# Two cross-attention layers with mixture-of-experts feed-forward and LoRA expert blocks

A Trainium2 kernel in raw Bass, and a series of changes to it. Each change is traced through the code, then its result is given.

The kernel runs two transformer layers over eight 128-token tiles kept in `x`: a cross-attention with gated experts, then a second cross-attention followed by a dense block with routed LoRA experts. Float32 operands are split into `hi` and `lo` float32r parts, and `three` lists the three products that `mm_group` sums in a PSUM bank. Each engine has a `Queue` whose `did` attaches one increment to an instruction and returns the token that other queues pass to `wait`. `Ring` hands out buffers in turn together with the token of their last reader, and `Landing` adds one DMA semaphore per buffer. Each phase has its own SBUF scope; the printed ends of the second and third phases call `fence()` before the scope is closed, so all queues wait for the four compute queues before the bytes are reused.

## The inputs

The reference program's inputs, by name, type and shape:

~~~text
x: float32 [8, 128, 512]
ctx_4096: float32 [8, 128, 512]
L0_xattn_Wq: float32 [512, 512]
L0_xattn_bq: float32 [512]
L0_xattn_Wk: float32 [512, 128]
L0_xattn_bk: float32 [128]
L0_xattn_Wv: float32 [512, 128]
L0_xattn_bv: float32 [128]
L0_xattn_Wo: float32 [512, 512]
L0_xattn_bo: float32 [512]
L0_ffn_gate_w: float32 [16, 512]
L0_ffn_bias: float32 [16]
L0_ffn_Wg: float32 [16, 256, 512]
L0_ffn_Wu: float32 [16, 256, 512]
L0_ffn_Wd: float32 [16, 512, 256]
L0_ffn_Sg: float32 [256, 512]
L0_ffn_Su: float32 [256, 512]
L0_ffn_Sd: float32 [512, 256]
L1_xattn_Wq: float32 [512, 4096]
L1_xattn_Wk: float32 [512, 512]
L1_xattn_Wv: float32 [512, 512]
L1_xattn_Wo: float32 [4096, 512]
L1_ffn_weight: float32 [512, 512]
L1_ffn_lora_A: float32 [8, 512, 16]
L1_ffn_lora_B: float32 [8, 16, 512]
L1_ffn_gw1: float32 [32, 512]
L1_ffn_gb1: float32 [32]
L1_ffn_ln_gamma: float32 [32]
L1_ffn_ln_beta: float32 [32]
L1_ffn_gw2: float32 [8, 32]
L1_ffn_gb2: float32 [8]
~~~

## The kernel

This version passes the check below. Parts that the changes do not touch are left out, as marked.

~~~python
from contextlib import ExitStack
import concourse.bass as bass
from concourse import mybir
F32 = mybir.dt.float32
F32R = mybir.dt.float32r
U32 = mybir.dt.uint32
ALU = mybir.AluOpType
ACT = mybir.ActivationFunctionType
AX = mybir.AxisListType
P = 128
B = 8
D = 512
KT = D // P
HB = B // 2
HT = HB * P
LN_EPS = 1e-5
H0, KV0, HD0 = 32, 8, 16
G0 = H0 // KV0
E0, TOP0, I0 = 16, 4, 256
IT = I0 // P
H1, KV1 = 32, 4
UH = 4
UNITS = H1 // UH
SCALE0 = 0.25
SCALE1 = float(P) ** -0.5
E1, TOP1, R1 = 8, 2, 16
G1 = 4 * E1
SMALL = P + G1
CAPACITY = int(3.0 * B * P / E1)
C_ID, C_SEL, C_ONES, C_MASK, C_IOTA, C_EPS = 0, 128, 640, 768, 772, 788
CONST = 789
class Queue:
    def __init__(self, eng, sem):
        self.eng, self.sem, self.count, self.seen = eng, sem, 0, {}
    def wait(self, *tokens):
        for t in tokens:
            if t is None:
                continue
            sem, value = t
            if self.seen.get(sem.name, 0) < value:
                self.eng.wait_ge(sem, value)
                self.seen[sem.name] = value
    def did(self, ins):
        self.count += 1
        ins.then_inc(self.sem, 1)
        return (self.sem, self.count)
    def last(self):
        return (self.sem, self.count)
class Ring:
    def __init__(self, bufs):
        self.bufs, self.reader, self.at = bufs, [None] * len(bufs), 0
        self.taken = [False] * len(bufs)
    def take(self):
        i = self.at % len(self.bufs)
        self.at += 1
        assert not self.taken[i], "taken before its last reader is known"
        self.taken[i] = True
        return i, self.bufs[i], self.reader[i]
    def release(self, i, token):
        self.reader[i], self.taken[i] = token, False
class Landing(Ring):
    def __init__(self, bufs, sems):
        super().__init__(bufs)
        self.sems, self.fills = sems, [0] * len(bufs)
    def filled(self, i, ins):
        self.fills[i] += 1
        ins.then_inc(self.sems[i], 16)
        return (self.sems[i], 16 * self.fills[i])
def three(hi_lo_a, hi_lo_b):
    (ah, al), (bh, bl) = hi_lo_a, hi_lo_b
    return (ah, bh), (ah, bl), (al, bh)
def layers_kernel(nc, A, out):
    with ExitStack() as whole:
        scope = [whole]
        def sb(name, shape, dt=F32):
            return scope[-1].enter_context(nc.sbuf_tensor(name, shape, dt))
        def pair(name, shape):
            return sb(name + "_hi", shape, F32R), sb(name + "_lo", shape, F32R)
        def sem(name):
            return whole.enter_context(nc.semaphore(name))
        pe = Queue(nc.tensor, sem("pe_done"))
        act = Queue(nc.scalar, sem("act_done"))
        dve = Queue(nc.vector, sem("dve_done"))
        pool = Queue(nc.gpsimd, sem("pool_done"))
        sp = Queue(nc.sync, sem("sp_unused"))
        def load(dst, src, sem_):
            nc.sync.dma_start(dst, src).then_inc(sem_, 16)
            return (sem_, 16)
        def loaded(name, dst, src):
            return load(dst, src, sem("ld_" + name))
        def split(hi, lo, src, ready, free=None, hi_on=None):
            if hi_on is pool:
                pool.wait(*ready, free)
                t = pool.did(nc.gpsimd.tensor_copy(hi, src))
            else:
                act.wait(*ready, free)
                t = act.did(nc.scalar.activation(hi, src, ACT.Copy))
            dve.wait(t, *ready, free)
            return dve.did(nc.vector.tensor_tensor(lo, src, hi.bitcast(F32), ALU.subtract))
        def mm_group(dst, pairs, mark=True):
            pairs = list(pairs)
            for n, (a, b) in enumerate(pairs):
                ins = nc.tensor.matmul(dst, a, b, start=(n == 0), stop=(n == len(pairs) - 1))
            return pe.did(ins) if mark else None
        def fence():
            tokens = [q.last() for q in (pe, act, dve, pool) if q.count]
            for q in (pe, act, dve, pool, sp):
                q.wait(*tokens)
        bank = [whole.enter_context(nc.psum_tensor(f"bank{i}", [P, 512], F32)) for i in range(8)]
        x = sb("x", [P, B, D])
        x_ready = [None] * B
        xnA = pair("xnA", [P, KT, HT])
        consts = sb("consts", [P, CONST])
        ident = consts[:, C_ID:C_ID + P]
        ones = consts[:, C_ONES:C_ONES + P]
        eps = consts[:, C_EPS:C_EPS + 1]
        iota = consts[:, C_IOTA:C_IOTA + 16]
        stats = sb("stats", [P, B, 6])
        moments = sb("moments", [P, B, 2])
        rstd = sb("rstd", [P, B])
        xn = [sb(f"xn{i}", [P, D]) for i in range(2)]
        xn_ring = Ring(xn)
        t_const = loaded("consts", consts[:, :], A["consts"])
        s_x = [sem(f"ld_x{b}") for b in range(B)]
        def layer_norm(tiles, dest, banks, dest_free=None):
            b0 = tiles[0]
            for b in tiles:
# ... lines 128 to 130 left out
                t = dve.did(nc.vector.bn_aggr(moments[:, b, :], stats[:, b, :]))
            act.wait(t, t_const)
            r = rstd[:, b0:b0 + len(tiles)]
            t = act.did(nc.scalar.activation(r, moments[:, b0:b0 + len(tiles), 1], ACT.Sqrt, bias=eps))
            dve.wait(t)
            t_r = dve.did(nc.vector.reciprocal(r, r))
            for n, b in enumerate(tiles):
# ... lines 138 to 141 left out
                j, ps, ps_free = banks.take()
                pe.wait(t, t_const, ps_free)
                for k in range(KT):
                    ins = nc.tensor.transpose(ps[:, k * P:(k + 1) * P], buf[:, k * P:(k + 1) * P], ident)
# ... lines 146 to 150 left out
                banks.release(j, t)
            return t
        with ExitStack() as phase:
            scope.append(phase)
# ... lines 155 to 158 left out
            wo = pair("wo0", [P, KT, D])
            sel = sb("sel", [P, KT, P], F32R)
            qT = pair("q0T", [P, KT, HT])
            kT = pair("k0T", [P, HT])
            kd = [pair(f"k0d{i}", [P, KT, G0, P]) for i in range(2)]
            v = sb("v0", [P, HB, P])
            vp = [pair(f"v0p{i}", [P, KV0, P]) for i in range(2)]
            bq = sb("bq0", [P, KT])
            bk = sb("bk0", [P, 1])
            bv = sb("bv0", [P, P])
            bo = sb("bo0", [P, D])
            ctxT_raw = sb("ctx0_raw", [P, KT, HT])
            PR = 4
            pr = sb("p0", [P, PR, G0, P])
            sx = sb("sx0", [P, PR, 4, G0])
            pT = [pair(f"p0T{i}", [P, HT]) for i in range(2)]
            aT = pair("a0T", [P, G0 * P])
            small_raw = pr[:, 0:2, :, :]
            mask = consts[:, C_MASK:C_MASK + G0]
            s_ctx = sem("ld_ctx0")
            for b in range(HB):
                x_ready[b] = load(x[:, b, :], A["x"][b], s_x[b])
            t_wq = loaded("wq0", w_raw[:, :, :], A["wq0"])
            nc.sync.dma_start(ctxT_raw[:, :, :], A["ctxT"][0]).then_inc(s_ctx, 16)
            t_ctx = (s_ctx, 16)
            t_kv = loaded("wkv0", small_raw, A["wkv0"])
            t_bq = loaded("bq0", bq[:, :], A["bq0"])
            t_bk = loaded("bk0", bk[:, :], A["bk0"])
            t_bv = loaded("bv0", bv[:, :], A["bv0"].broadcast_to([P, P]))
            t_bo = loaded("bo0", bo[:, :], A["bo0"].broadcast_to([P, D]))
            for b in range(HB, B):
                x_ready[b] = load(x[:, b, :], A["x"][b], s_x[b])
            t_zero = []
            for hi, lo in vp:
                for half_ in (hi, lo):
                    t_zero.append(pool.did(nc.gpsimd.memset(half_[:, :, :].bitcast(F32), 0.0)))
            dve.wait(t_const)
            t_sel = dve.did(nc.vector.tensor_copy(
                sel[:, :, :], consts[:, C_SEL:C_SEL + KT * P].rearrange("p (m c) -> p m c", m=KT)))
            banks = Ring(bank[0:4])
            s_ring, t_ring = Ring(bank[0:3]), Ring(bank[3:5])
            o_ring, y_ring = Ring(bank[5:6]), Ring(bank[6:8])
            t_w = {}
            for k in range(KT):
                t_w["q"] = split(wq[0][:, k, :], wq[1][:, k, :], w_raw[:, k, :], [t_wq])
            sp.wait(t_w["q"])
            t_wo = loaded("wo0", w_raw[:, :, :], A["wo0"])
            for n in range(2):
                t_w["kv"] = split(wkv[0][:, n], wkv[1][:, n], small_raw[:, n], [t_kv])
            qT_free = kT_free = v_free = xn_free = ctx_free = aT_free = None
            pr_ring, pT_ring, kd_ring, vp_ring = Ring(range(PR)), Ring(pT), Ring(kd), Ring(vp)
            for half in range(2):
                t_xn = layer_norm(range(half * HB, half * HB + HB), xnA, banks, xn_free)
                for k in range(KT):
                    t_c = split(ctxT[0][:, k, :], ctxT[1][:, k, :], ctxT_raw[:, k, :], [t_ctx], ctx_free)
                if half == 0:
                    pr_ring.release(0, t_w["kv"])
                    pr_ring.release(1, t_w["kv"])
                    sp.wait(t_c)
                    nc.sync.dma_start(ctxT_raw[:, :, :], A["ctxT"][1]).then_inc(s_ctx, 16)
                    t_ctx = (s_ctx, 32)
                for b in range(half * HB, half * HB + HB):
                    pool.wait(t_xn, t_bo)
                    x_ready[b] = pool.did(nc.gpsimd.tensor_tensor(x[:, b, :], x[:, b, :], bo[:, :], ALU.add))
                j, ps, free = banks.take()
                pe.wait(free, t_c, t_w["kv"])
                t = mm_group(ps[:, :], [q for k in range(KT) for q in three(
                    (wkv[0][:, 0, k, :], wkv[1][:, 0, k, :]), (ctxT[0][:, k, :], ctxT[1][:, k, :]))])
# ... lines 227 to 268 left out
                def keys_repeat(b):
                    st = row.setdefault(b, {})
                    j, ps, free = y_ring.take()
                    pe.wait(free, t_k, t_sel)
                    cols = slice(b * P, (b + 1) * P)
                    for m in range(KT):
                        t = mm_group(ps[:, m * P:(m + 1) * P], [(sel[:, m, :], kT[0][:, cols]),
                                                                (sel[:, m, :], kT[1][:, cols])])
                    st["rep"] = (j, ps, t)
                    st["kd"] = kd_ring.take()
# ... lines 279 to 291 left out
                def values_spread(b):
                    st = row[b]
                    w, buf, free = st["vp"] = vp_ring.take()
                    dst = [bass.AP(tensor=q.tensor, offset=q.offset, ap=[list(q.ap[0]), [P + HD0, KV0], [1, HD0]])
                           for q in (h[:, :, :].rearrange("p a c -> p (a c)") for h in buf)]
                    act.wait(*t_zero)
                    st["t_v"] = split(dst[0], dst[1], v[:, b, :].rearrange("p (a d) -> p a d", a=KV0), [t_v], free)
                def scores(i):
                    b, kv = units[i]
                    rows, m = slice(64 * (kv % 2), 64 * (kv % 2) + 64), kv // 2
                    kb = row[b]["kd"][1]
                    sj, ps, free = s_ring.take()
                    pe.wait(free, t_q, row[b]["t_kd"])
                    t = mm_group(ps[:, :], three(
                        tuple(q[rows, m, b * P:(b + 1) * P] for q in qT),
                        tuple(k[rows, m, :, :] for k in kb)))
                    if kv == KV0 - 1:
                        kd_ring.release(row[b]["kd"][0], t)
                    state[i] = {"s": (sj, ps, t)}
                def softmax_max(i):
                    st = state[i]
                    sj, ps, t = st["s"]
                    j, _, free = st["pr"] = pr_ring.take()
                    dve.wait(t)
                    t = dve.did(nc.vector.tensor_reduce(sx[:, j, 0, :], ps[:, :].rearrange("p (h k) -> p h k", h=G0),
                                                        AX.X, ALU.max))
                    dve.wait(t)
                    st["nb"] = dve.did(nc.vector.tensor_scalar(sx[:, j, 1, :], sx[:, j, 0, :], -SCALE0, None, ALU.mult))
                def softmax_exp(i):
                    st = state[i]
                    sj, ps, _ = st["s"]
                    j, _, free = st["pr"]
                    act.wait(st["nb"], free)
                    for g in range(G0):
                        t = act.did(nc.scalar.activation(
                            pr[:, j, g, :], ps[:, g * P:(g + 1) * P], ACT.Exp,
                            bias=sx[:, j, 1, g:g + 1], scale=SCALE0, accum_out=sx[:, j, 2, g:g + 1]))
                    s_ring.release(sj, t)
                    st["e"] = t
                def softmax_norm(i):
                    st = state[i]
                    j = st["pr"][0]
                    dve.wait(st["e"])
                    t = dve.did(nc.vector.reciprocal(sx[:, j, 3, :], sx[:, j, 2, :]))
                    pool.wait(t, st["e"])
                    for g in range(G0):
                        t = pool.did(nc.gpsimd.tensor_scalar(pr[:, j, g, :], pr[:, j, g, :], sx[:, j, 3, g:g + 1],
                                                             1.0, ALU.mult, ALU.mult))
                    st["p"] = t
                def turn(i):
                    st = state[i]
                    j = st["pr"][0]
                    tj, ps, free = t_ring.take()
                    pe.wait(free, st["p"], t_const)
                    for g in range(G0):
                        ins = nc.tensor.transpose(ps[:, g * P:(g + 1) * P], pr[:, j, g, :], ident)
                    t = pe.did(ins)
                    pr_ring.release(j, t)
                    pj, buf, free = pT_ring.take()
                    t = split(buf[0][:, :], buf[1][:, :], ps[:, :], [t], free)
                    t_ring.release(tj, t)
                    st["pT"] = (pj, buf, t)
# ... lines 354 to 372 left out
                def project_out(b):
                    nonlocal aT_free
                    yj, yps, yfree = y_ring.take()
                    pe.wait(yfree, row[b]["a"], t_w["o"])
                    t = mm_group(yps[:, :], [q for g in range(G0) for q in three(
                        (aT[0][:, g * P:(g + 1) * P], aT[1][:, g * P:(g + 1) * P]),
                        (wo[0][:, g, :], wo[1][:, g, :]))])
                    aT_free = t
                    tile = half * HB + b
                    dve.wait(t, x_ready[tile])
                    t = dve.did(nc.vector.tensor_tensor(x[:, tile, :], yps[:, :], x[:, tile, :], ALU.add))
                    x_ready[tile] = t
                    y_ring.release(yj, t)
# ... lines 386 to 389 left out
                LAG_T, LAG_A = 2, 3
# ... lines 391 to 420 left out
        with ExitStack() as phase:
# ... lines 422 to 424 left out
            CH = 512
# ... lines 426 to 447 left out
            def fetch(e):
                i, buf, free = land.take()
                sp.wait(free)
                fetched[e] = (i, buf, land.filled(i, nc.sync.dma_start(
                    buf[:, :, :, :], A["wffn"][e])))
# ... lines 453 to 456 left out
                def piece(a, c):
                    def go():
                        t = split(dst[0][:, a, c, :], dst[1][:, a, c, :], buf[:, a, c, :], [t_in], free)
                        ready[e][2] = t
                        if (a, c) == (2, 1):
                            land.release(i, t)
                            if e + 2 <= E0:
                                fetch(e + 2)
                    return go
                chunks.extend((e, piece(a, c)) for a in range(3) for c in range(2))
            def background(n):
                for _ in range(min(n, len(chunks))):
                    chunks.pop(0)[1]()
# ... lines 470 to 485 left out
                        def wcol(part, k):
                            return w[part][:, a, k // 2, (k % 2) * I0 + it * P:(k % 2) * I0 + (it + 1) * P]
# ... lines 488 to 525 left out
            def top(src, mx_, idx, idxf, onehot, k, n_exp, t):
# ... lines 527 to 533 left out
                t = dve.did(nc.vector.tensor_copy(idxf[:, :, :], idx[:, :, 0:k]))
                dve.wait(t, t_const)
                return dve.did(nc.vector.tensor_tensor(
                    onehot[:, :, :, :], idxf[:, :, :].unsqueeze(3).broadcast_to([P, B, k, n_exp]),
# ... lines 538 to 556 left out
            t = dve.did(nc.vector.tensor_tensor(cw[:, :, :], cw[:, :, :], sc[:, :, :], ALU.mult))
            t2 = dve.did(nc.vector.tensor_reduce(ssum[:, :], mx[:, :, 0:TOP0], AX.X, ALU.add))
            dve.wait(t2)
            t2 = dve.did(nc.vector.tensor_scalar(ssum[:, :], ssum[:, :], 1e-20, None, ALU.add))
            dve.wait(t2)
            t2 = dve.did(nc.vector.reciprocal(ssum[:, :], ssum[:, :]))
            dve.wait(t2)
            t_cw = dve.did(nc.vector.tensor_tensor(
                cw[:, :, :], cw[:, :, :], ssum[:, :].unsqueeze(2).broadcast_to([P, B, E0]), ALU.mult))
# ... lines 566 to 578 left out
            output(*before)
            fence()
            scope.pop()
        with ExitStack() as phase:
            scope.append(phase)
            kT = pair("k1T", [P, KV1, 2, HT])
            v = pair("v1", [P, 2, HB, D])
            head = [pair(f"w1q{i}", [P, KT, P]) for i in range(4)]
            outw = [pair(f"w1o{i}", [P, D]) for i in range(2 * UH)]
            raw = [sb(f"w1_raw{i}", [P, D]) for i in range(2)]
            qT = [pair(f"q1T{i}", [P, UH, HT]) for i in range(2)]
            pr = [sb(f"p1_{i}", [P, UH, 2 * P]) for i in range(2)]
            pT = pair("p1T", [P, 2, UH * P])
            aT = pair("a1T", [P, UH * P])
            mx = [sb(f"mx1_{i}", [P, 4 * UH]) for i in range(4)]
            land = Landing(raw, [sem(f"ld_w1{i}") for i in range(2)])
            head_ring, out_ring = Ring(head), Ring(outw)
            s_ring = Ring(bank[0:4])
            t_ring, o_ring, y_ring = Ring(bank[4:5]), Ring(bank[5:6]), Ring(bank[6:8])
            pr_ring = Ring(pr)
            q_free = [None, None]
            pT_free = [None, None]
            aT_free = None
            xn_free = None
            kv_free = None
            def step_weights(u, b):
                n = UH * u + b + UH + 2
                w = [("wq1", n, head_ring)] if n < H1 else []
                if b >= 2 and u + 1 < UNITS:
                    w += [("wo1", UH * (u + 1) + 2 * (b - 2) + h, out_ring) for h in range(2)]
                return w
            stream = []
            for half in range(2):
                stream += [("wk1", g, head_ring) for g in range(KV1)]
                stream += [("wv1", k, out_ring) for k in range(KT)]
                stream += [("wq1", h, head_ring) for h in range(UH)]
                stream += [("wo1", h, out_ring) for h in range(UH)]
                stream += [("wq1", UH + n, head_ring) for n in range(2)]
                for u in range(UNITS):
                    for b in range(HB):
                        stream += step_weights(u, b)
            loads, splits = list(stream), []
            have = {"head": [], "out": []}
            def fetch():
                if loads:
                    name, n, ring = loads.pop(0)
                    i, buf, free = land.take()
                    sp.wait(free)
                    t = land.filled(i, nc.sync.dma_start(buf[:, :], A[name][n]))
                    splits.append((ring, i, buf, t))
            def weight():
                if not splits:
                    return
                ring, i, buf, t_in = splits.pop(0)
                j, dst, free = ring.take()
                if ring is head_ring:
                    hi, lo = (q[:, :, :].rearrange("p k c -> p (k c)") for q in dst)
                else:
                    hi, lo = (q[:, :] for q in dst)
                t = split(hi, lo, buf[:, :], [t_in], free)
                land.release(i, t)
                have["head" if ring is head_ring else "out"].append((j, dst, t))
                fetch()
            for _ in raw:
                fetch()
            def project(w, t_w_, src, t_src, dst, dst_free, ring=s_ring):
                sj, ps, free = ring.take()
                pe.wait(free, t_w_, *t_src)
                t = mm_group(ps[:, :], [q for k in range(KT) for q in three(
                    (w[0][:, k, :], w[1][:, k, :]), (src[0][:, k, :], src[1][:, k, :]))])
                t2 = split(dst[0], dst[1], ps[:, :], [t], dst_free)
                ring.release(sj, t2)
                return t, t2
            s_ctx = [sem(f"ld_ctx1{i}") for i in range(2)]
            n_ctx = [0, 0]
            for half in range(2):
# ... lines 655 to 662 left out
                for _ in range(KV1):
                    weight()
                wk = have["head"]
                have["head"] = []
# ... lines 667 to 669 left out
                for _ in range(KT):
                    weight()
                wv = have["out"]
                have["out"] = []
                def value_tiles(part, src, t_src):
                    for b in range(HB):
                        cols = slice(b * P, (b + 1) * P)
                        sj, ps, free = s_ring.take()
                        pe.wait(free, *t_src, *[w[2] for w in wv])
                        t = mm_group(ps[:, :], [q for k in range(KT) for q in three(
                            (src[0][:, k, cols], src[1][:, k, cols]), (wv[k][1][0][:, :], wv[k][1][1][:, :]))])
                        t2 = split(v[0][:, part, b, :], v[1][:, part, b, :], ps[:, :], [t], kv_free)
                        s_ring.release(sj, t2)
                    return t, t2
                t_cfree, _ = value_tiles(0, ctxT, [t_c])
                q_free[1] = t_cfree
                t_xn = layer_norm(range(half * HB, half * HB + HB), xnA, y_ring, xn_free)
                for g in range(KV1):
                    t, t_kx = project(wk[g][1], wk[g][2], xnA, [t_xn],
                                      (kT[0][:, g, 1, :], kT[1][:, g, 1, :]), kv_free)
                    head_ring.release(wk[g][0], t)
                t, t_kv = value_tiles(1, xnA, [t_xn])
                for k in range(KT):
                    out_ring.release(wv[k][0], t)
                steps = [(u, b) for u in range(UNITS) for b in range(HB)]
                state, t_qs = {}, {}
                def query(n):
                    nonlocal xn_free
                    u, h = divmod(n, UH)
                    j, w, t_w_ = have["head"].pop(0)
                    dst = qT[u % 2]
                    t, t2 = project(w, t_w_, xnA, [t_xn], (dst[0][:, h, :], dst[1][:, h, :]), q_free[u % 2],
                                    y_ring)
                    head_ring.release(j, t)
                    xn_free = t
                    if h == UH - 1:
                        t_qs[u] = t2
                def scores(i):
                    u, b = steps[i]
                    g = u * UH // (H1 // KV1)
                    tok = slice(b * P, (b + 1) * P)
                    q = qT[u % 2]
                    st = state[i] = {"s": []}
                    for pr_ in range(UH // 2):
                        sj, ps, free = s_ring.take()
                        pe.wait(free, t_qs[u], t_kv)
                        for hh in range(2):
                            h = 2 * pr_ + hh
                            t = mm_group(ps[:, hh * 2 * P:(hh + 1) * 2 * P], three(
                                (q[0][:, h, tok], q[1][:, h, tok]),
                                (kT[0][:, g, :, tok], kT[1][:, g, :, tok])))
                        st["s"].append((sj, ps, t))
                    if b == HB - 1:
                        q_free[u % 2] = t
                def softmax_max(i):
                    st = state[i]
                    m = mx[i % 4]
                    for n, (_, ps, t) in enumerate(st["s"]):
                        dve.wait(t)
                        t = dve.did(nc.vector.tensor_reduce(
                            m[:, 2 * n:2 * n + 2], ps[:, :].rearrange("p (h k) -> p h k", h=2), AX.X, ALU.max))
                    dve.wait(t)
                    st["nb"] = dve.did(nc.vector.tensor_scalar(m[:, UH:2 * UH], m[:, 0:UH], -SCALE1, None, ALU.mult))
                def softmax_exp(i):
                    st = state[i]
                    st["j"], _, free = pr_ring.take()
                    j, m = st["j"], mx[i % 4]
                    act.wait(st["nb"], free)
                    for n, (sj, ps, _) in enumerate(st["s"]):
                        for hh in range(2):
                            h = 2 * n + hh
                            t = act.did(nc.scalar.activation(
                                pr[j][:, h, :], ps[:, hh * 2 * P:(hh + 1) * 2 * P], ACT.Exp,
                                bias=m[:, UH + h:UH + h + 1], scale=SCALE1,
                                accum_out=m[:, 2 * UH + h:2 * UH + h + 1]))
                        s_ring.release(sj, t)
                    st["e"] = t
                def softmax_norm(i):
                    st = state[i]
                    j, m = st["j"], mx[i % 4]
                    dve.wait(st["e"])
                    t = dve.did(nc.vector.reciprocal(m[:, 3 * UH:4 * UH], m[:, 2 * UH:3 * UH]))
                    pool.wait(t, st["e"])
                    for h in range(UH):
                        t = pool.did(nc.gpsimd.tensor_scalar(
                            pr[j][:, h, :], pr[j][:, h, :], m[:, 3 * UH + h:3 * UH + h + 1],
                            1.0, ALU.mult, ALU.mult))
                    st["p"] = t
                def turn(i, part):
                    st = state[i]
                    tj, ps, free = t_ring.take()
                    pe.wait(free, st["p"], t_const)
                    for h in range(UH):
                        ins = nc.tensor.transpose(ps[:, h * P:(h + 1) * P],
                                                  pr[st["j"]][:, h, part * P:(part + 1) * P], ident)
                    t = pe.did(ins)
                    t2 = split(pT[0][:, part, :], pT[1][:, part, :], ps[:, :], [t], pT_free[part])
                    t_ring.release(tj, t2)
                    st.setdefault("pT", []).append(t2)
                    if part == 1:
                        pr_ring.release(st["j"], t)
                def attend(i):
                    nonlocal aT_free
                    st = state[i]
                    u, b = steps[i]
                    g = u * UH // (H1 // KV1)
                    oj, ps, free = o_ring.take()
                    pe.wait(free)
# ... lines 778 to 781 left out
                    for n, (a, c) in enumerate(prs):
                        pe.wait(st["pT"][n // 3])
                        ins = nc.tensor.matmul(ps[:, :], a, c, start=(n == 0), stop=(n == 5))
                        if n % 3 == 2:
                            t = pT_free[n // 3] = pe.did(ins)
                    t2 = split(aT[0][:, :], aT[1][:, :], ps[:, :], [t], aT_free)
                    o_ring.release(oj, t2)
                    st["a"] = t2
                def project_out(i):
                    nonlocal aT_free
                    st = state.pop(i)
                    u, b = steps[i]
                    if b == 0:
                        wos[u] = [have["out"].pop(0) for _ in range(UH)]
                    ws = wos[u]
                    yj, ps, free = y_ring.take()
                    pe.wait(free, st["a"], *[w[2] for w in ws])
                    t = mm_group(ps[:, :], [q for h in range(UH) for q in three(
                        (aT[0][:, h * P:(h + 1) * P], aT[1][:, h * P:(h + 1) * P]),
                        (ws[h][1][0][:, :], ws[h][1][1][:, :]))])
                    aT_free = t
                    if b == HB - 1:
                        for w in ws:
                            out_ring.release(w[0], t)
                    tile = half * HB + b
                    dve.wait(t, x_ready[tile])
                    t = dve.did(nc.vector.tensor_tensor(x[:, tile, :], ps[:, :], x[:, tile, :], ALU.add))
                    x_ready[tile] = t
                    y_ring.release(yj, t)
                wos = {}
                for h in range(2 * UH):
                    weight()
                for n in range(UH):
                    query(n)
                weight()
                weight()
                query(UH)
                n_steps = len(steps)
                for i in range(-1, n_steps + 2):
                    u, b = steps[i] if 0 <= i < n_steps else (UNITS, 0)
                    if i + 1 < n_steps:
                        scores(i + 1)
                        softmax_max(i + 1)
                    if 0 <= i < n_steps:
                        softmax_exp(i)
                    if 1 <= i <= n_steps:
                        turn(i - 1, 0)
                    if 0 <= i < n_steps:
                        softmax_norm(i)
                    if 0 <= i < n_steps and i + UH + 1 < H1:
                        query(i + UH + 1)
                    if 1 <= i <= n_steps:
                        turn(i - 1, 1)
                    if i >= 2:
                        project_out(i - 2)
                    if 0 <= i < n_steps:
                        for _ in step_weights(u, b):
                            weight()
                    if 1 <= i <= n_steps:
                        attend(i - 1)
                kv_free = pe.last()
            fence()
            scope.pop()
        with ExitStack() as phase:
            scope.append(phase)
# ... lines 847 to 859 left out
            gates = sb("gates", [P, B, E1])
            mx = sb("mxg", [P, B, 8])
            mi_ = sb("mig", [P, B, 8], U32)
            mif = sb("migf", [P, B, TOP1])
            oh = sb("ohg", [P, B, TOP1, E1])
            gk = sb("gk", [P, B, TOP1])
            allowed = sb("allowed", [P, TOP1, E1])
            w1 = sb("w1g", [P, B, E1])
            lo_a = [pair(f"loa{i}", [P, P]) for i in range(2)]
            t_m = loaded("wm", wm_raw[:, :, :], A["wm1"])
            t_s = loaded("ws", ws_raw[:, :, :], A["ws1"])
            t_l = loaded("lb", lb_raw[:, :], A["lb1"])
            t_vec = loaded("vecs", vecs[:, :], A["vecs1"].broadcast_to([P, 3 * G1 + E1]))
            t_gw2 = loaded("gw2", gw2[:, :, :], A["gw2"].broadcast_to([P, E1, G1]))
            for k in range(KT):
                t_ws = split(ws[0][:, k, :], ws[1][:, k, :], ws_raw[:, k, :], [t_s])
            lo_ring = Ring(bank[0:2])
            t_xn = [layer_norm(range(h * HB, h * HB + HB), xnT[h], lo_ring) for h in range(2)]
            for k in range(KT):
# ... lines 879 to 900 left out
            def dense(b):
                h, cols = b // HB, slice((b % HB) * P, (b % HB + 1) * P)
                mj, ps, free = main_ring.take()
                pe.wait(free, t_wm)
                t = mm_group(ps[:, :], [q for k in range(KT) for q in three(
                    (xnT[h][0][:, k, cols], xnT[h][1][:, k, cols]), (wm[0][:, k, :], wm[1][:, k, :]))])
                dve.wait(t, x_ready[b])
                x_ready[b] = dve.did(nc.vector.tensor_tensor(x[:, b, :], ps[:, :], x[:, b, :], ALU.add))
                main_ring.release(mj, x_ready[b])
            dense_left = list(range(B))
            routed = [0]
            def bc(ap, n):
                return ap.unsqueeze(2).broadcast_to([P, B, n])
            def bv_(k0, n):
                return vecs[:, k0:k0 + n].unsqueeze(1).broadcast_to([P, B, n])
            def v_(ins):
                t = dve.did(ins)
                routed[0] += 1
                if dense_left and routed[0] % 3 == 0:
                    dense(dense_left.pop(0))
                dve.wait(t)
                return t
            TT, TS = nc.vector.tensor_tensor, nc.vector.tensor_scalar
            dve.wait(t_h)
# ... lines 925 to 938 left out
            v_(TT(prod[:, :, :, :], h_[:, :, :].unsqueeze(2).broadcast_to([P, B, E1, G1]),
                  gw2[:, :, :].unsqueeze(1).broadcast_to([P, B, E1, G1]), ALU.mult))
            v_(nc.vector.tensor_reduce(gates[:, :, :], prod[:, :, :, :], AX.X, ALU.add))
            t = v_(TT(gates[:, :, :], gates[:, :, :], bv_(3 * G1, E1), ALU.add))
            t_oh = top(gates, mx, mi_, mif, oh, TOP1, E1, t)
            v_(TT(gk[:, :, :], mx[:, :, 0:TOP1], mx[:, :, 0:1].broadcast_to([P, B, TOP1]), ALU.subtract))
            act.wait(dve.last())
            t = act.did(nc.scalar.activation(gk[:, :, :], gk[:, :, :], ACT.Exp))
            cps = bank[0]
            pe.wait(t_oh, lo_ring.reader[0], t_const)
            t_cnt = mm_group(cps[:, 0:TOP1 * E1], [(ones, oh[:, b, :, :].rearrange("p k e -> p (k e)"))
                                                   for b in range(B)])
            dve.wait(t_cnt)
            v_(TS(allowed[:, :, :], cps[:, 0:TOP1 * E1].rearrange("p (k e) -> p k e", k=TOP1),
                  float(CAPACITY), 1.0 / R1, ALU.is_le, ALU.mult))
            dve.wait(t)
            v_(nc.vector.tensor_reduce(st1[:, :], gk[:, :, :], AX.X, ALU.add))
            v_(nc.vector.reciprocal(st1[:, :], st1[:, :]))
            v_(TT(gk[:, :, :], gk[:, :, :], bc(st1[:, :], TOP1), ALU.mult))
# ... lines 958 to 968 left out
            turn_ring.release(0, t_w1)
            s_out = sem("stored")
            for b in range(B):
                tj, ps, free = turn_ring.take()
# ... lines 973 to 983 left out
                lora_ring.release(rj, t)
                sp.wait(t)
                nc.sync.dma_start(out[b], x[:, b, :]).then_inc(s_out, 16)
            nc.sync.wait_ge(s_out, 16 * B)
            scope.pop()
def constants():
    import numpy as np
    c = np.zeros((P, CONST), np.float32)
    c[:, C_ID:C_ID + P] = np.eye(P)
    for m in range(KT):
        for col in range(P):
            j, d = col // (G0 * HD0), col % HD0
            c[(2 * m + j) * HD0 + d, C_SEL + m * P + col] = 1.0
    c[:, C_ONES:C_ONES + P] = 1.0
    for p in range(P):
        c[p, C_MASK + (p // HD0) % G0] = 1.0
    c[:, C_IOTA:C_IOTA + 16] = np.arange(16)
    c[:, C_EPS] = LN_EPS
    return c
def layout(i):
    import numpy as np
    def rows(w):
        return w.reshape(w.shape[0] // P, P, w.shape[1]).transpose(1, 0, 2)
    def row(v):
        return v.reshape(1, -1)
    a = {k: np.asarray(v) for k, v in i.items()}
    wffn = np.stack([
        np.stack([rows(w.T).reshape(P, 2, 512) for w in (g, u, d)], axis=1)
        for g, u, d in [(a["L0_ffn_Sg"], a["L0_ffn_Su"], a["L0_ffn_Sd"]),
                        *zip(a["L0_ffn_Wg"], a["L0_ffn_Wu"], a["L0_ffn_Wd"])]])
    by_head = lambda w: rows(w).reshape(P, KT, w.shape[1] // P, P).transpose(2, 0, 1, 3).reshape(-1, P, D)
    lora_a = a["L1_ffn_lora_A"].transpose(1, 0, 2).reshape(D, E1 * R1)
    laid = {
        "consts": constants(),
        "x": a["x"],
        "ctxT": rows(a["ctx_4096"].reshape(B * P, D).T).reshape(P, KT, 2, HT).transpose(2, 0, 1, 3),
        "wq0": rows(a["L0_xattn_Wq"]),
        "wkv0": np.stack([rows(a["L0_xattn_Wk"]), rows(a["L0_xattn_Wv"])], axis=1),
        "wo0": a["L0_xattn_Wo"].reshape(KV0, G0, HD0, D).transpose(0, 2, 1, 3).reshape(P, G0, D),
        "bq0": a["L0_xattn_bq"].reshape(KT, P).T,
        "bk0": a["L0_xattn_bk"].reshape(P, 1),
        "bv0": row(a["L0_xattn_bv"]),
        "bo0": row(a["L0_xattn_bo"]),
        "gate0": rows(a["L0_ffn_gate_w"].T),
        "gbias0": row(a["L0_ffn_bias"]),
        "wffn": wffn,
        "wk1": by_head(a["L1_xattn_Wk"]),
        "wv1": a["L1_xattn_Wv"].reshape(KT, P, D),
        "wq1": by_head(a["L1_xattn_Wq"]),
        "wo1": a["L1_xattn_Wo"].reshape(H1, P, D),
        "wm1": rows(a["L1_ffn_weight"].T),
        "ws1": rows(np.concatenate([lora_a, a["L1_ffn_gw1"].T], axis=1)),
        "lb1": a["L1_ffn_lora_B"].reshape(E1 * R1, D),
        "vecs1": row(np.concatenate([a["L1_ffn_gb1"], a["L1_ffn_ln_gamma"], a["L1_ffn_ln_beta"], a["L1_ffn_gb2"]])),
        "gw2": a["L1_ffn_gw2"].reshape(1, E1, G1),
    }
    return {k: np.ascontiguousarray(v) for k, v in laid.items()}
def kernel(**inputs):
    import concourse.bacc as bacc
    from concourse.bass_utils import run_bass_kernel_spmd
    laid = layout(inputs)
    nc = bacc.Bacc("TRN2", target_bir_lowering=False, num_devices=1)
    A = {name: nc.dram_tensor("in_" + name, a.shape, mybir.dt.from_np(a.dtype), kind="ExternalInput").ap()
         for name, a in laid.items()}
    out = nc.dram_tensor("out", (B, P, D), F32, kind="ExternalOutput").ap()
    layers_kernel(nc, A, out)
    r = run_bass_kernel_spmd(nc, [{"in_" + name: a for name, a in laid.items()}], core_ids=[0])
    return r.results[0]["out"]
~~~

## The check

Each version is built for the chip and then run in the instruction-level simulator with its race detector on. The run must end, and the outputs must be finite and agree with the reference within bounds. A version can fail by a data race (a PSUM bank conflict among them), a semaphore race, a deadlock, NaN or inf, wrong values, a read of memory that it has not written, or a refusal by the build. The simulator fills memory that was never written with NaN and refuses most reads of bytes that still belong to an earlier tile.

## Change 1, to the kernel above

~~~diff
--- before.py
+++ after.py
@@ -702,8 +702,7 @@
                                     y_ring)
                     head_ring.release(j, t)
                     xn_free = t
-                    if h == UH - 1:
-                        t_qs[u] = t2
+                    t_qs[u] = t2
                 def scores(i):
                     u, b = steps[i]
                     g = u * UH // (H1 // KV1)
~~~

In the second attention, `query` now records its split token in `t_qs[u]` after every head instead of only after the last head of a unit. Two things are to be checked: whether `t_qs[u]` covers all `UH` heads of `qT[u % 2]` when `scores` waits on it, and whether no later `query` overwrites those heads before the unit's last `scores` has read them.

`query(n)` writes head `n % 4` of unit `n // 4`. Queries 0 to 4 come before the loop, and pass `i` calls `scores(i + 1)` first and `query(i + UH + 1)` later. Unit `u` is first scored in pass `4u - 1`. For `u = 0` its four heads are queried before the loop; for later units pass `4u - 2` has already called `query(4u + 3)`, head 3. Passes `4u - 1` to `4u + 2` query only unit `u + 1`, so every `scores` of unit `u` finds head 3's token in `t_qs[u]`. VectorE is a strict FIFO (the Trainium skill, "TensorE: Matmul & The Clock Gate"), and each `lo` instruction follows a wait on its `hi` copy, so this count covers all four heads.

For `u` up to 5, the next writer of `qT[u % 2]` is `query(4u + 8)`, called in pass `4u + 3`. `scores(4u + 3)` ran in pass `4u + 2` and stored its token in `q_free[u % 2]`. `project` hands that token to `split`, where both `act.wait` and `dve.wait` take it before writing.

Verdict: it passes the check.

Result: the version passed the check.

## Change 2, to the kernel above

~~~diff
--- before.py
+++ after.py
@@ -822,18 +822,18 @@
                     if i + 1 < n_steps:
                         scores(i + 1)
                         softmax_max(i + 1)
-                    if 0 <= i < n_steps:
-                        softmax_exp(i)
                     if 1 <= i <= n_steps:
                         turn(i - 1, 0)
-                    if 0 <= i < n_steps:
-                        softmax_norm(i)
                     if 0 <= i < n_steps and i + UH + 1 < H1:
                         query(i + UH + 1)
                     if 1 <= i <= n_steps:
                         turn(i - 1, 1)
+                    if i + 1 < n_steps:
+                        softmax_exp(i + 1)
                     if i >= 2:
                         project_out(i - 2)
+                    if i + 1 < n_steps:
+                        softmax_norm(i + 1)
                     if 0 <= i < n_steps:
                         for _ in step_weights(u, b):
                             weight()
~~~

In the second attention's step loop, `softmax_exp` and `softmax_norm` now run for step `i + 1`, after `turn(i - 1, 1)`, instead of for step `i`. Two things are to be checked: whether `pr_ring` has a released buffer each time `softmax_exp(i + 1)` takes one, and whether the new order of waits on the engine queues leaves no cycle among `scores`, `softmax_norm`, `turn` and `project_out`.

`pr_ring` has two buffers, and only `turn` with `part == 1` releases one. At `i = -1` step 0 takes index 0, and at `i = 0` step 1 takes index 1. At `i = 1`, `turn(0, 1)` releases index 0 and `softmax_exp(2)` then takes it. In every later pass `turn(i - 1, 1)` again stands above `softmax_exp(i + 1)`, so the assertion in `take` holds. The stored `pe_done` count includes the increments of both parts, and `act.wait(st["nb"], free)` waits for it before the buffer is written.

`turn(i - 1, 0)` needs `st["p"]`, which `softmax_norm(i - 1)` set in pass `i - 2`. `project_out(i - 2)` needs `st["a"]` from `attend(i - 2)` in pass `i - 1`. `scores(i + 1)` takes two of four `s_ring` banks, and `softmax_exp` releases both in the same pass.

`did` returns a token only once its instruction is traced, so every wait names an instruction traced earlier, and each queue also follows trace order. A circle would need one wait that points forward, and there is none.

Verdict: it passes the check.

Result: the version passed the check.

## Change 3, to the kernel above

~~~diff
--- before.py
+++ after.py
@@ -945,6 +945,8 @@
             act.wait(dve.last())
             t = act.did(nc.scalar.activation(gk[:, :, :], gk[:, :, :], ACT.Exp))
             cps = bank[0]
+            t_ones = pool.did(nc.gpsimd.memset(ones, 1.0))
+            pe.wait(t_ones)
             pe.wait(t_oh, lo_ring.reader[0], t_const)
             t_cnt = mm_group(cps[:, 0:TOP1 * E1], [(ones, oh[:, b, :, :].rearrange("p k e -> p (k e)"))
                                                    for b in range(B)])
@@ -990,11 +992,6 @@
     import numpy as np
     c = np.zeros((P, CONST), np.float32)
     c[:, C_ID:C_ID + P] = np.eye(P)
-    for m in range(KT):
-        for col in range(P):
-            j, d = col // (G0 * HD0), col % HD0
-            c[(2 * m + j) * HD0 + d, C_SEL + m * P + col] = 1.0
-    c[:, C_ONES:C_ONES + P] = 1.0
     for p in range(P):
         c[p, C_MASK + (p // HD0) % G0] = 1.0
     c[:, C_IOTA:C_IOTA + 16] = np.arange(16)
~~~

The last phase now fills `ones` with a GpSimd memset that the tensor queue waits for, and `constants()` no longer writes the `C_SEL` and `C_ONES` columns. Two things are to be checked: whether the memset of `ones` is complete before the `t_cnt` matmuls read it, and whether the `C_SEL` columns of `consts` hold the selector pattern when they are copied into `sel`.

`t_ones = pool.did(nc.gpsimd.memset(ones, 1.0))` attaches its increment to the memset itself, and `pe.wait(t_ones)` stands before the `t_cnt` group. A GpSimd write completes only when its data has landed in SBUF (the Trainium skill, "GPSIMD Engine Reference"). All 128 columns of `ones` therefore hold 1.0 for each of the eight matmuls.

`constants()` starts from `np.zeros((P, CONST), np.float32)`. The remaining lines fill only the columns of `C_ID`, `C_MASK`, `C_IOTA` and `C_EPS`, so columns 128 to 639, the `C_SEL` block, stay zero. The kernel still copies `consts[:, C_SEL:C_SEL + KT * P]` into `sel` after `dve.wait(t_const)`. The copy is well ordered, and it copies 512 columns of zeros.

In `keys_repeat` every `mm_group` has `sel[:, m, :]` as its stationary operand, so all four column blocks come out as 0.0 whatever `kT` holds. With zero repeated keys the first attention's scores are all equal, and each of the 128 keys gets weight 1/128. The keys no longer affect the result, and `out` departs from the reference.

Verdict: it gives wrong values.

Result: the version gave wrong values.

~~~text
output 0 (8, 128, 512): relative error 3.283e-01 (under 2e-2 is asked for); farthest at (1, 12, 189): 3.301668643951416 for -1.929098129272461
~~~

## Change 4, on top of change 1

~~~diff
--- before.py
+++ after.py
@@ -602,7 +602,7 @@
             xn_free = None
             kv_free = None
             def step_weights(u, b):
-                n = UH * u + b + UH + 2
+                n = UH * u + b + UH + 1
                 w = [("wq1", n, head_ring)] if n < H1 else []
                 if b >= 2 and u + 1 < UNITS:
                     w += [("wo1", UH * (u + 1) + 2 * (b - 2) + h, out_ring) for h in range(2)]
@@ -613,7 +613,7 @@
                 stream += [("wv1", k, out_ring) for k in range(KT)]
                 stream += [("wq1", h, head_ring) for h in range(UH)]
                 stream += [("wo1", h, out_ring) for h in range(UH)]
-                stream += [("wq1", UH + n, head_ring) for n in range(2)]
+                stream += [("wq1", UH, head_ring)]
                 for u in range(UNITS):
                     for b in range(HB):
                         stream += step_weights(u, b)
@@ -693,9 +693,8 @@
                     out_ring.release(wv[k][0], t)
                 steps = [(u, b) for u in range(UNITS) for b in range(HB)]
                 state, t_qs = {}, {}
-                def query(n):
+                def query(u, h):
                     nonlocal xn_free
-                    u, h = divmod(n, UH)
                     j, w, t_w_ = have["head"].pop(0)
                     dst = qT[u % 2]
                     t, t2 = project(w, t_w_, xnA, [t_xn], (dst[0][:, h, :], dst[1][:, h, :]), q_free[u % 2],
@@ -810,11 +809,9 @@
                 wos = {}
                 for h in range(2 * UH):
                     weight()
-                for n in range(UH):
-                    query(n)
+                for h in range(UH):
+                    query(0, h)
                 weight()
-                weight()
-                query(UH)
                 n_steps = len(steps)
                 for i in range(-1, n_steps + 2):
                     u, b = steps[i] if 0 <= i < n_steps else (UNITS, 0)
@@ -827,8 +824,8 @@
                         turn(i - 1, 0)
                     if 0 <= i < n_steps:
                         softmax_norm(i)
-                    if 0 <= i < n_steps and i + UH + 1 < H1:
-                        query(i + UH + 1)
+                    if u + 1 < UNITS:
+                        query(u + 1, b)
                     if 1 <= i <= n_steps:
                         turn(i - 1, 1)
                     if i >= 2:
~~~

`query` now takes a unit and a head, the step loop calls `query(u + 1, b)`, and one fewer `wq1` weight is prefetched. Two things are to be checked: whether the `wq1` order in `stream` matches the pops from `have["head"]`, and whether all `UH` heads of `qT` for a unit are written and covered by `t_qs` before that unit's first `scores`.

`stream` lists `wq1` 0 to 3, then 4, then `n = UH * u + b + UH + 1`, which is 5 and up. The prologue pops 0 to 3. Pass `i = 4u + b` pops for `query(u + 1, b)`, index `i + 4`, and later adds index `i + 5`. The order matches through weight 31, so each head gets its own weight.

Pass `i` calls `scores(i + 1)` before `query(u + 1, b)`. At `i = 7`, `steps[7]` is `(1, 3)`, so `scores(8)`, the first of unit 2, is traced before `query(2, 3)`. The version it starts from records `t_qs[u]` after every head, so `t_qs[2]` exists and is head 2's token. `pe.wait(free, t_qs[u], t_kv)` passes without head 3.

The matmul for `h = 3` then reads `qT[0]`, where head 3 still holds unit 0's query. The new value comes from a matmul behind it, and matmuls complete in program order (the Trainium skill, "TensorE: Matmul & The Clock Gate"), so there is no race, only a stale read. The first `scores` of units 1 to 7 all lack their own head 3. For unit 1, `qT[1]` holds no earlier query of the same half; `q_free[1] = t_cfree` indicates that the context was staged there, so that read finds written but wrong bytes. Tiles 0 and 4 come out wrong.

Verdict: it gives wrong values.

Result: the version gave wrong values.

~~~text
output 0 (8, 128, 512): relative error 8.916e-02 (under 2e-2 is asked for); farthest at (0, 1, 386): -2.2742204666137695 for 0.4265461564064026
~~~
